# A change to a kernel

A Trainium2 kernel in raw Bass. Each change is traced through the code before it is run; then its result is given, and at the end why.

## The inputs

From the reference program:

~~~python
kernel_name = 'mk_vit_tower_d1_tok_img1024_r4_acc035'
~~~

The reference program's inputs, by name, type and shape:

~~~text
x: float32 [64, 3, 96, 96]
L0_tok_W1: float32 [768, 256]
L0_tok_b1: float32 [256]
L0_tok_W2: float32 [256, 256]
L0_tok_b2: float32 [256]
L0_attn_q_w: float32 [256, 256]
L0_attn_q_b: float32 [256]
L0_attn_k_w: float32 [256, 256]
L0_attn_k_b: float32 [256]
L0_attn_v_w: float32 [256, 256]
L0_attn_v_b: float32 [256]
L0_attn_o_w: float32 [256, 256]
L0_attn_o_b: float32 [256]
L0_ffn_task_ids: int32 [4]
L0_ffn_gw1: float32 [256, 512]
L0_ffn_gb1: float32 [512]
L0_ffn_gw2: float32 [512, 8]
L0_ffn_gb2: float32 [8]
L0_ffn_We1: float32 [8, 256, 512]
L0_ffn_be1: float32 [8, 512]
L0_ffn_We2: float32 [8, 512, 256]
L0_ffn_be2: float32 [8, 256]
L0_ffn_Ws1: float32 [256, 512]
L0_ffn_bs1: float32 [512]
L0_ffn_Ws2: float32 [512, 256]
L0_ffn_bs2: float32 [256]
~~~

## The kernel

This version passes the check below. Parts that the changes do not touch are left out, as marked.

~~~python
import concourse.bass as bass
from concourse import mybir
from contextlib import ExitStack
F32 = mybir.dt.float32
BF16 = mybir.dt.bfloat16
I32 = mybir.dt.int32
U32 = mybir.dt.uint32
ALU = mybir.AluOpType
ACT = mybir.ActivationFunctionType
AX = mybir.AxisListType
ds = bass.ds
P = 128
IMAGES, SEQ = 64, 36
D = 256
CD = D // P
KP = 768 // P
H, DH = 16, 16
HC = H // CD
HID = 512
CH = HID // P
E = 8
T = IMAGES * SEQ
NG = 3 * SEQ
GROUPS = -(-IMAGES // 3)
NL = T - (GROUPS - 1) * NG
ROW = D + 2
REGION = T + P
DUMMY = E * REGION
TILES = 2 * T // P + E - 1
EPS = 1e-5
QUART = 4
C_ID = 0
C_MASK = C_ID + P
C_HEAD = C_MASK + NG
C_TRI = C_HEAD + HC
C_IOTA = C_TRI + P
C_BASE = C_IOTA + E
C_LT = C_BASE + E
C_J = C_LT + E * E
C_TOK = C_J + TILES * E
C_PADT = C_TOK + GROUPS
C_VALID = C_PADT + 1
C_N = C_VALID + 1
CHOOSE = 4
ROUTE = 17
VGAP = P - DH
class Group:
    def __init__(self, turns, turn, r, count):
        self.turns, self.turn, self.r = turns, turn, r
        self.g = turn * turns + r
        self.par = r % 2
        known = isinstance(self.g, int)
        self.exists = not known or 0 <= self.g < count
        self.n = NL if known and self.g == GROUPS - 1 else NG
    def use(self, slots):
        return self.turn * (self.turns // slots) + self.r // slots + 1
def wait(engine, semaphore, value):
    if isinstance(value, int) and value <= 0:
        return
    engine.wait_ge(semaphore, value)
def wait_alone(engine, semaphore, value):
    if isinstance(value, int) and value <= 0:
        return
    engine.wait_ge(semaphore, value)
    if not isinstance(value, int):
        engine.nop(nofuse=True)
def pipeline(engine, step, depth, count=GROUPS, turns=2):
    start = -(-(depth + 2) // turns) * turns
    stop = (count - 1) // turns * turns
    def run(turn, u):
        step(lambda s: Group(turns, turn + (u - s) // turns, (u - s) % turns, count))
    for t in range(start):
        run(t // turns, t % turns)
    with engine.Fori(start // turns, stop // turns) as turn:
        for u in range(turns):
            run(turn, u)
    for t in range(stop, count + depth):
        run(t // turns, t % turns)
def spread(ap, shape):
    return ap.unsqueeze(1).broadcast_to(shape)
def spread_in(ap, shape):
    return ap.unsqueeze(2).broadcast_to(shape)
def vit_kernel(nc, a):
    ctx = ExitStack()
    with ctx:
        def sb(name, shape, dt=F32):
            return ctx.enter_context(nc.sbuf_tensor(name, shape, dt))
        def sem(name):
            return ctx.enter_context(nc.semaphore(name))
        const = sb("const", [P, C_N])
# ... lines 91 to 98 left out
        wqk = sb("wqk", [P, CD, 2 * D])
# ... lines 100 to 106 left out
        b1c, qkbc = cols[:, 0:CD], cols[:, CD:3 * CD]
# ... lines 108 to 112 left out
        resid = sb("resid", [P, GROUPS * D])
# ... lines 114 to 133 left out
        def pair(*shape):
            return [piece(*shape), piece(*shape)]
# ... lines 136 to 140 left out
        q_t = pair(CD, NG)
# ... lines 142 to 150 left out
        xn_t = sb("xn_t", [P, CD, NG])
        k_t = sb("k_t", [P, CD, NG])
# ... lines 153 to 173 left out
        before = [batch(E) for i in range(2)]
# ... lines 175 to 185 left out
        counts, ntile, start_t, end_t = (tf[:, i * E:(i + 1) * E] for i in range(4))
        wt = tf[:, 4 * E:5 * E]
        tb = [tf[:, 8 * E + i * TILES * E:8 * E + (i + 1) * TILES * E].rearrange("p (j e) -> p j e", e=E)
              for i in range(5)]
        table_f = sb("table_f", [1, 3 * TILES])
        table = sb("table", [1, 2 * TILES], I32)
        count_i = sb("count_i", [1, 2 * E], I32)
        lt_tmp = sb("lt_tmp", [1, E * E])
        left = [0]
        def late(*shape):
            n = shape[0] * (shape[1] if len(shape) > 1 else 1)
            v = routed[:, left[0]:left[0] + n]
            left[0] += n
            assert left[0] <= GROUPS * D
            return v if len(shape) == 1 else v.rearrange("p (c n) -> p c n", c=shape[0])
# ... lines 201 to 209 left out
        bank = [ctx.enter_context(nc.psum_tensor(f"bank{i}", [P, 512], F32)) for i in range(8)]
        def view(b, c, n):
            return bank[b][:, 0:c * NG].rearrange("p (c n) -> p c n", n=NG)[:, :, 0:n]
        S = {name: sem(name) for name in """
# ... lines 214 to 227 left out
        def _(sp):
            def load(dst, src, s, n=16):
                sp.dma_start(dst, src).then_inc(S[s], 16)
# ... lines 231 to 250 left out
            def step(at):
                G = at(0)
                if isinstance(G.g, int) and G.g < 2:
                    return
                load_patch(G)
# ... lines 256 to 278 left out
            def tile_load(j, u):
                r = sp.value_load(table[0:1, ds(j, 1)], min_val=0, max_val=DUMMY)
                wait(sp, S["xet_done"], j - 3)
                wait(sp, S["meta_done"], j - 3)
                sp.dma_start(xe[u], a["slots"][ds(r, P), :]).then_inc(S[f"xe{u}_in"], 16)
            for j in range(4):
                tile_load(j, j)
# ... lines 286 to 288 left out
            for j in range(TILES // 4 * 4, TILES):
                tile_load(j, j % 4)
            sp.wait_ge(S["added"], 16 * TILES)
        @block.tensor
        def _(pe):
# ... lines 294 to 303 left out
            def token(G):
                n = G.n
                pe.wait_ge(S["silu_done"], G.g + 1)
                wait(pe, S["v_ready"], G.g)
                for c in range(CD):
                    last = mm(bank[5][0:n, 0:D], silu[:, c, 0:n], w2[:, c, :], start=c == 0, stop=c == CD - 1)
                last.then_inc(S["tok_done"], 1)
            def norm1_t(G):
                n = G.n
                pe.wait_ge(S["ln1_done"], G.g + 1)
                for c in range(CD):
                    last = nc.tensor.transpose(bank[4][:, c * NG:c * NG + n], xn[0:n, c * P:(c + 1) * P],
                                               ident[0:n, 0:n])
                last.then_inc(S["t1_done"], 1)
            def qkv(G):
                n = G.n
                pe.wait_ge(S["xnt_ready"], G.g + 1)
                wait(pe, S["k_ready"], G.g)
                wait(pe, S["xn2t_ready"], G.g - 1)
                for m in range(2 * CD):
                    for k in range(CD):
                        last = mm(bank[6][:, m * NG:m * NG + n], wqk[:, k, m * P:(m + 1) * P], xn_t[:, k, 0:n],
                                  start=k == 0, stop=k == CD - 1)
                last.then_inc(S["qk_done"], 1)
                wait(pe, S["rt_ready"], G.g)
                for k in range(CD):
                    last = mm(bank[5][0:n, 0:D], xn_t[:, k, 0:n], wv[:, k, :], start=k == 0, stop=k == CD - 1)
                last.then_inc(S["v_done"], 1)
            def scores(G):
                n = G.n
                pe.wait_ge(S["q_ready"], G.g + 1)
                pe.wait_ge(S["km_ready"], G.g + 1)
                for j in range(H // QUART):
                    wait(pe, S["probt_ready"], (G.g - 1) * 4 + j + 1)
                    o = view(j, QUART, n)[0:n]
                    c = j * QUART // HC
                    mm(o, q_t[G.par][:, c, 0:n], km[G.par][:, j * QUART:(j + 1) * QUART, 0:n], start=True, stop=False)
                    m = spread(mask_bf[0:n, 0:n], [n, QUART, n])
                    mm(o, ident_bf[0:n, 0:n], m, start=False, stop=True).then_inc(S["score_done"], 1)
            def probs_t(G):
                n = G.n
                for j in range(H // QUART):
                    pe.wait_ge(S["exp_done"], G.g * 4 + j + 1)
                    for i in range(QUART):
                        last = nc.tensor.transpose(bank[j][0:n, i * NG:i * NG + n], prob[0:n, j * QUART + i, 0:n],
                                                   ident[0:n, 0:n])
                    last.then_inc(S["pt_done"], 1)
            def values(G):
                n = G.n
                pe.wait_ge(S["probt_ready"], G.g * 4 + 4)
                pe.wait_ge(S["v_ready"], G.g + 1)
                wait(pe, S["x1_done"], G.g)
                for h in range(H):
                    at = VGAP + h * P - DH * (h % HC)
                    c = h // HC
                    last = mm(bank[7][:, c * NG:c * NG + n], v_wide[G.par][0:n, at:at + P], prob_t[0:n, h, 0:n],
                              start=h % HC == 0, stop=h % HC == HC - 1)
                last.then_inc(S["pv_done"], 1)
            def sums_t(G):
                n = G.n
                pe.wait_ge(S["rsum_done"], G.g * 3 + 3)
                nxt = min(G.g + 2, GROUPS) if isinstance(G.g, int) else G.g + 2
                pe.wait_ge(S["ln1_done"], nxt)
                for c in range(CD):
                    last = nc.tensor.transpose(bank[5][:, c * NG:c * NG + n],
                                               rsum_w[0:n, c * HC:(c + 1) * HC, :].rearrange("p h d -> p (h d)"),
                                               ident[0:n, 0:n])
                last.then_inc(S["rt_done"], 1)
            def project(G):
                n = G.n
                pe.wait_ge(S["attt_ready"], G.g + 1)
                for c in range(CD):
                    last = mm(bank[7][0:n, 0:D], att_t[:, c, 0:n], wo[:, c, :], start=c == 0, stop=c == CD - 1)
                last.then_inc(S["o_done"], 1)
            def norm2_t(G):
                n = G.n
                pe.wait_ge(S["ln2_done"], G.g + 1)
                nxt = min(G.g + 2, GROUPS) if isinstance(G.g, int) else G.g + 2
                pe.wait_ge(S["k_ready"], nxt)
                wait(pe, S["xn2t_ready"], G.g)
                for c in range(CD):
                    last = nc.tensor.transpose(bank[6][:, c * NG:c * NG + n], xn2[0:n, c * P:(c + 1) * P],
                                               ident[0:n, 0:n])
                last.then_inc(S["t3_done"], 1)
            def step_a(at):
                new, mid, old = at(0), at(1), at(2)
                if new.exists:
                    embed(new)
                if mid.exists:
                    scores(mid)
                if new.exists:
                    token(new)
                if old.exists:
                    project(old)
                if mid.exists:
                    probs_t(mid)
                if new.exists:
                    norm1_t(new)
                if mid.exists:
                    values(mid)
                if old.exists:
                    norm2_t(old)
                if mid.exists:
                    sums_t(mid)
                if new.exists:
                    qkv(new)
            for s in "w1_in const_in w2_in wqk_in wv_in wo_in".split():
# ... lines 411 to 413 left out
            def route_hidden(G):
                n = G.n
                wait(pe, S["gelu_done"], G.g - 1)
                for m in range(CH):
                    for k in range(CD):
                        last = mm(bank[G.par][:, m * NG:m * NG + n], gw1[:, k, m * P:(m + 1) * P],
                                  xn2t_all[:, k, ds(G.g * NG, n)], start=k == 0, stop=k == CD - 1)
                last.then_inc(S["gh_done"], 1)
            def route_logits(G):
                n = G.n
                pe.wait_ge(S["gelu_done"], G.g + 1)
                wait(pe, S["logit_out"], G.g - 1)
                for c in range(CH):
                    last = mm(bank[2 + G.par][0:E, 0:n], gw2[:, c, :], gh[G.par][:, c, 0:n], start=c == 0,
                              stop=c == CH - 1)
                last.then_inc(S["logit_done"], 1)
            def logits_t(G):
                n = G.n
                wait(pe, S["choose"], (G.g - 2) * CHOOSE + 1)
                wait_alone(pe, S["logit_out"], G.g + 1)
                nc.tensor.transpose(bank[4 + G.par][0:n, 0:E], logit_t[G.par][:, 0:n], ident[0:E, 0:E]).then_inc(
                    S["logitt_done"], 1)
            def step_b(at):
                new, mid, old = at(0), at(1), at(2)
                if new.exists:
                    route_hidden(new)
                if mid.exists:
                    route_logits(mid)
                if old.exists:
                    logits_t(old)
# ... lines 444 to 448 left out
            def rank():
                pe.wait_ge(S["route"], 11)
                ranks = bank[6][0:NG, 0:GROUPS * E]
                mm(ranks, tri[0:NG, 0:NG], chosen[0:NG].rearrange("p g e -> p (g e)"), start=True, stop=False)
                mm(ranks, ones[0:NG, 0:NG], before[1][0:NG].rearrange("p g e -> p (g e)"), start=False,
                   stop=True).then_inc(S["rank_done"], 1)
                mm(bank[7][0:1, 0:E], ones[0:NG, 0:1], count_all[0:NG, :], start=True, stop=True).then_inc(
                    S["totals_done"], 1)
            def shared_hidden(G):
                n = G.n
                wait(pe, S["shgelu_done"], G.g - 1)
                for m in range(CH):
                    for k in range(CD):
                        last = mm(bank[G.par][:, m * NG:m * NG + n], ws1[:, k, m * P:(m + 1) * P],
                                  xn2t_all[:, k, ds(G.g * NG, n)], start=k == 0, stop=k == CD - 1)
                last.then_inc(S["sh_done"], 1)
            def shared_out(G):
                n = G.n
                pe.wait_ge(S["shgelu_done"], G.g + 1)
                wait(pe, S["acc_ready"], G.g - 1)
                for c in range(CH):
                    last = mm(bank[4 + G.par][0:n, 0:D], gh[G.par][:, c, 0:n], ws2[:, c, :],
                              start=c == 0, stop=c == CH - 1)
                last.then_inc(S["so_done"], 1)
            def step_c(at):
                if at(0).exists:
                    shared_hidden(at(0))
                if at(1).exists:
                    shared_out(at(1))
                if isinstance(at(0).g, int) and at(0).g == 2:
                    rank()
# ... lines 480 to 489 left out
            def expert_of(G):
                return pe.value_load(table[0:1, ds(G.g + TILES, 1)], min_val=0, max_val=E - 1)
            def rows_t(G):
                u4 = G.r
                wait(pe, S["xet_ready"], G.g - 1)
                pe.wait_ge(S[f"xe{u4}_in"], 16 * G.use(4))
                for c in range(CD):
                    last = nc.tensor.transpose(bank[G.par][:, c * P:(c + 1) * P], xe[u4][:, c * P:(c + 1) * P],
                                               ident[:, :])
                last.then_inc(S["xet_done"], 1)
            def up(G):
                e = expert_of(G)
                pe.wait_ge(S["xet_ready"], G.g + 1)
                wait(pe, S["epre_done"], G.g - 1)
                for k in range(CD):
                    last = mm(bank[2 + G.par][:, :], xe_t[G.par][:, k, :], we1[:, ds(e * (CD * HID) + k * HID, HID)],
                              start=k == 0, stop=k == CD - 1)
                last.then_inc(S["eh_done"], 1)
            def hidden_t(G):
                pe.wait_ge(S["egelu_done"], G.g + 1)
                wait(pe, S["eht_ready"], G.g - 1)
                for c in range(CH):
                    last = nc.tensor.transpose(bank[4 + G.par][:, c * P:(c + 1) * P], ehid[G.par][:, c * P:(c + 1) * P],
                                               ident[:, :])
                last.then_inc(S["eht_done"], 1)
# ... lines 515 to 522 left out
            def step_d(at):
                if at(1).exists:
                    up(at(1))
                if at(0).exists:
                    rows_t(at(0))
                if at(3).exists:
                    down(at(3))
                if at(2).exists:
                    hidden_t(at(2))
            pipeline(pe, step_d, 3, TILES, 4)
        @block.scalar
        def _(act):
            def act_tanh(G):
                wait(act, S["silu_done"], G.g)
                act.wait_ge(S["pre_done"], G.g + 1)
                nc.scalar.activation(tanh_h[:, :, 0:G.n], pre[:, :, 0:G.n], ACT.Tanh, scale=0.5).then_inc(
                    S["tanh_done"], 1)
            def act_rt(G):
                act.wait_ge(S["rt_done"], G.g + 1)
                nc.scalar.copy(rsum_t[:, :, 0:G.n], view(5, CD, G.n)).then_inc(S["rt_ready"], 1)
            def act_exp(G, j):
                n = G.n
                act.wait_ge(S["diff_done"], G.g * 4 + j + 1)
                wait(act, S["pt_done"], (G.g - 1) * 4 + j + 1)
                wait(act, S["rsum_done"], (G.g - 1) * 3 + 1)
                nc.scalar.activation(prob[0:n, j * QUART:(j + 1) * QUART, 0:n], diff[j % 2][0:n, :, 0:n], ACT.Exp,
                                     scale=DH ** -0.5).then_inc(S["exp_done"], 1)
            def act_probt(G, j):
                n = G.n
                act.wait_ge(S["pt_done"], G.g * 4 + j + 1)
                wait(act, S["pv_done"], G.g)
                nc.scalar.copy(prob_t[0:n, j * QUART:(j + 1) * QUART, 0:n], view(j, QUART, n)[0:n]).then_inc(
                    S["probt_ready"], 1)
            def act_xnt(G):
                act.wait_ge(S["t1_done"], G.g + 1)
                nc.scalar.copy(xn_t[:, :, 0:G.n], view(4, CD, G.n)).then_inc(S["xnt_ready"], 1)
            def act_xn2t(G):
                act.wait_ge(S["t3_done"], G.g + 1)
                nc.scalar.copy(xn2t_all[:, :, ds(G.g * NG, G.n)], view(6, CD, G.n)).then_inc(S["xn2t_ready"], 1)
            def act_qk(G):
                n = G.n
                act.wait_ge(S["qk_done"], G.g + 1)
                for c in range(CD):
                    last = nc.scalar.activation(q_t[G.par][:, c, 0:n], bank[6][:, c * NG:c * NG + n], ACT.Identity,
                                                bias=qkbc[:, c:c + 1])
                last.then_inc(S["q_ready"], 1)
                wait(act, S["km_ready"], G.g)
                for c in range(CD):
                    m = CD + c
                    last = nc.scalar.activation(k_t[:, c, 0:n], bank[6][:, m * NG:m * NG + n], ACT.Identity,
                                                bias=qkbc[:, m:m + 1])
                last.then_inc(S["k_ready"], 1)
            def step_a(at):
                new, mid, old = at(0), at(1), at(2)
                if new.exists:
                    act_tanh(new)
                if mid.exists:
                    act_exp(mid, 0)
                    act_exp(mid, 1)
                    act_exp(mid, 2)
                    act_probt(mid, 0)
                    act_exp(mid, 3)
                    act_probt(mid, 1)
                    act_probt(mid, 2)
                    act_probt(mid, 3)
                if new.exists:
                    act_xnt(new)
                if old.exists:
                    act_xn2t(old)
                if mid.exists:
                    act_rt(mid)
                if new.exists:
                    act_qk(new)
            act.wait_ge(S["cols_in"], 16)
            pipeline(act, step_a, 2)
            def act_gelu(G):
                n = G.n
                act.wait_ge(S["gh_done"], G.g + 1)
                wait(act, S["logit_done"], G.g - 1)
                for m in range(CH):
                    last = nc.scalar.activation(gh[G.par][:, m, 0:n], bank[G.par][:, m * NG:m * NG + n], ACT.Gelu,
                                                bias=gb1c[:, m:m + 1])
                last.then_inc(S["gelu_done"], 1)
            def step_b(at):
                if at(0).exists:
                    act_gelu(at(0))
            pipeline(act, step_b, 2)
            act.wait_ge(S["route"], 10)
            nc.scalar.activation(num[0:NG], num[0:NG], ACT.Tanh, scale=0.5).then_inc(S["htanh_done"], 1)
            def act_shared(G):
# ... lines 613 to 620 left out
            def acc_store(G):
                act.wait_ge(S["acc_ready"], G.g + 1)
                act.dma_start(a["acc"][ds(G.g * NG, G.n), :], resid[0:G.n, ds(G.g * D, D)]).then_inc(S["acc_in"], 16)
            def step_c(at):
                if at(0).exists:
                    act_shared(at(0))
                if at(2).exists:
                    acc_store(at(2))
            pipeline(act, step_c, 2)
            def act_rows(G):
                act.wait_ge(S["xet_done"], G.g + 1)
                nc.scalar.copy(xe_t[G.par][:, :, :], bank[G.par][:, 0:D].rearrange("p (c n) -> p c n", c=CD)).then_inc(
                    S["xet_ready"], 1)
            def act_egelu(G):
                act.wait_ge(S["epre_done"], G.g + 1)
                wait(act, S["eht_done"], G.g - 1)
                nc.scalar.activation(ehid[G.par][:, :], epre[:, :], ACT.Gelu_apprx_tanh).then_inc(S["egelu_done"], 1)
            def step_d(at):
                if at(0).exists:
                    act_rows(at(0))
                if at(1).exists:
                    act_egelu(at(1))
            pipeline(act, step_d, 3, TILES, 4)
        @block.vector
        def _(dve):
            V = nc.vector
# ... lines 647 to 664 left out
            def softmax(G, j):
                n = G.n
                dve.wait_ge(S["score_done"], G.g * 4 + j + 1)
                s = view(j, QUART, n)[0:n]
                wait(dve, S["diff_done"], G.g * 4 + j)
                V.reduce_max(smax[0:n, :], s, AX.X).then_inc(S["smax_done"], 1)
                dve.wait_ge(S["smax_done"], G.g * 4 + j + 1)
                wait(dve, S["exp_done"], G.g * 4 + j - 1)
                V.tensor_tensor(diff[j % 2][0:n, :, 0:n], s, spread_in(smax[0:n, :], [n, QUART, n]),
                                ALU.subtract).then_inc(S["diff_done"], 1)
            def dve_token(G):
                n = G.n
                dve.wait_ge(S["tok_done"], G.g + 1)
                wait(dve, S["base_done"], G.g)
                V.tensor_tensor(tok[0:n, :], bank[5][0:n, 0:D], b2r[0:n, :], ALU.add).then_inc(S["ln1_stat"], 1)
                wait_alone(dve, S["ln1_stat"], G.g * 3 + 1)
                V.bn_stats(stat[0:n, 0, :], tok[0:n, :]).then_inc(S["ln1_stat"], 1)
                wait_alone(dve, S["ln1_stat"], G.g * 3 + 2)
                V.bn_aggr(mv[0:n, 0, :], stat[0:n, 0:1, :]).then_inc(S["ln1_stat"], 1)
            def dve_norm1(G):
                n = G.n
                dve.wait_ge(S["ln1_rstd"], G.g * 2 + 2)
                wait(dve, S["t1_done"], G.g)
                V.tensor_scalar(xn[0:n, :], tok[0:n, :], mv[0:n, 0, 0:1], rstd[0:n, 0, :], ALU.subtract,
                                ALU.mult).then_inc(S["ln1_done"], 1)
            def dve_residual(G):
                n = G.n
                r = resid[0:n, ds(G.g * D, D)]
                dve.wait_ge(S["o_done"], G.g + 1)
                dve.wait_ge(S["base_done"], G.g + 1)
                V.tensor_tensor(r, bank[7][0:n, 0:D], r, ALU.add).then_inc(S["x1_done"], 1)
                wait_alone(dve, S["x1_done"], G.g + 1)
                V.bn_stats(stat[0:n, 1, :], r).then_inc(S["ln2_stat"], 1)
                wait_alone(dve, S["ln2_stat"], G.g * 2 + 1)
                V.bn_aggr(mv[0:n, 1, :], stat[0:n, 1:2, :]).then_inc(S["ln2_stat"], 1)
            def dve_norm2(G):
                n = G.n
                dve.wait_ge(S["ln2_rstd"], G.g * 2 + 2)
                wait(dve, S["t3_done"], G.g)
                wait(dve, S["routed_ready"], G.g)
                V.tensor_scalar(xn2[0:n, :], resid[0:n, ds(G.g * D, D)], mv[0:n, 1, 0:1], rstd[0:n, 1, :],
                                ALU.subtract, ALU.mult).then_inc(S["ln2_done"], 1)
            def dve_sums(G):
                n = G.n
                r = S["rsum_done"]
                dve.wait_ge(S["exp_done"], G.g * 4 + 4)
                V.reduce_sum(rsum[0:n, :], prob[0:n, :, 0:n], AX.X).then_inc(r, 1)
                dve.wait_ge(r, G.g * 3 + 1)
                V.reciprocal(rsum[0:n, :], rsum[0:n, :]).then_inc(r, 1)
                dve.wait_ge(r, G.g * 3 + 2)
                wait(dve, S["rt_done"], G.g)
                V.tensor_copy(rsum_w[0:n, :, :], spread_in(rsum[0:n, :], [n, H, DH])).then_inc(r, 1)
            def dve_attention(G):
                n = G.n
                dve.wait_ge(S["pv_done"], G.g + 1)
                dve.wait_ge(S["rt_ready"], G.g + 1)
                wait(dve, S["o_done"], G.g)
                V.tensor_tensor(att_t[:, :, 0:n], view(7, CD, n), rsum_t[:, :, 0:n], ALU.mult).then_inc(
                    S["attt_ready"], 1)
            def dve_values(G):
                n = G.n
                dve.wait_ge(S["v_done"], G.g + 1)
                dst = v_wide[G.par][0:n, VGAP:].rearrange("p (h d) -> p h d", d=P)[:, :, 0:DH]
                V.tensor_tensor(dst, bank[5][0:n, 0:D].rearrange("p (h d) -> p h d", d=DH),
                                vbr[0:n, :].rearrange("p (h d) -> p h d", d=DH), ALU.add).then_inc(S["v_ready"], 1)
            def step_a(at):
                new, mid, old = at(0), at(1), at(2)
                if new.exists:
                    dve_silu(new)
                if mid.exists:
                    softmax(mid, 0)
                    softmax(mid, 1)
                    softmax(mid, 2)
                if new.exists:
                    dve_token(new)
                if mid.exists:
                    softmax(mid, 3)
                if new.exists:
                    dve_norm1(new)
                if old.exists:
                    dve_residual(old)
                if mid.exists:
                    dve_sums(mid)
                if old.exists:
                    dve_norm2(old)
                if mid.exists:
                    dve_attention(mid)
                if new.exists:
                    dve_values(new)
# ... lines 754 to 757 left out
            def dve_logits(G):
                wait(dve, S["logitt_done"], G.g - 1)
                dve.wait_ge(S["logit_done"], G.g + 1)
                V.tensor_scalar(logit_t[G.par][:, 0:G.n], bank[2 + G.par][0:E, 0:G.n], gb2c, None, ALU.add).then_inc(
                    S["logit_out"], 1)
            def choose(G):
# ... lines 764 to 774 left out
            def of_group(x, width, G):
                return x[0:G.n].rearrange("p g e -> p (g e)")[:, ds(G.g * width, width)]
            def step_b(at):
                if at(1).exists:
                    dve_logits(at(1))
                if at(2).exists:
                    choose(at(2))
            dve.wait_ge(S["pv_done"], GROUPS)
            V.memset(top[:, GROUPS - 1, :], 0.0)
            V.memset(topf[:, GROUPS - 1, :], 0.0).then_inc(S["prep_dve"], 1)
            dve.wait_ge(S["prep_dve"], 2)
            pipeline(dve, step_b, 2)
            rt = S["route"]
            nth = [0]
            def after(instruction):
                nth[0] += 1
                instruction.then_inc(rt, 1)
                dve.wait_ge(rt, nth[0])
# ... lines 793 to 816 left out
            after(V.reciprocal(a2(gsum), a2(gsum)))
            after(V.tensor_tensor(gates[0:NG], a2(num)[:, :, 0:2], a2(gsum).broadcast_to([NG, GROUPS, 2]), ALU.mult))
            assert nth[0] == ROUTE, nth[0]
            dve.wait_ge(S["rank_done"], 1)
            after(V.tensor_tensor(a2(place_of), bank[6][0:NG, 0:GROUPS * E].rearrange("p (g e) -> p g e", e=E),
                                  spread(const[0:NG, C_BASE:C_BASE + E], [NG, GROUPS, E]), ALU.add))
            after(V.tensor_tensor(a2(hot_place), a2(hot), a2(place_of).unsqueeze(2).broadcast_to(four), ALU.mult))
            after(V.reduce_sum(slot_f[0:NG, :], a2(hot_place).rearrange("p g k e -> p (g k) e"), AX.X))
            st = S["table_steps"]
            done = [0]
            def then(instruction):
                done[0] += 1
                instruction.then_inc(st, 1)
                dve.wait_ge(st, done[0])
            def by_expert(x):
                return spread(x, [1, TILES, E])
            dve.wait_ge(S["totals_done"], 1)
            then(V.tensor_copy(counts, bank[7][0:1, 0:E]))
            then(V.tensor_copy(count_i[:, 0:E], counts))
            then(V.tensor_scalar(wt, counts, float(P - 1), None, ALU.add))
            then(V.tensor_copy(count_i[:, E:2 * E], wt))
            then(V.tensor_scalar(count_i[:, E:2 * E], count_i[:, E:2 * E], 7, None, ALU.logical_shift_right))
            then(V.tensor_copy(ntile, count_i[:, E:2 * E]))
            ltv = lt_tmp[:, :].rearrange("p (a b) -> p a b", b=E)
            then(V.tensor_tensor(ltv, const[0:1, C_LT:C_LT + E * E].rearrange("p (a b) -> p a b", b=E),
                                 spread(ntile, [1, E, E]), ALU.mult))
            then(V.reduce_sum(start_t, ltv, AX.X))
            then(V.tensor_tensor(end_t, start_t, ntile, ALU.add))
            then(V.scalar_tensor_tensor(out=wt, in0=start_t, scalar=-float(P), in1=const[0:1, C_BASE:C_BASE + E],
                                        op0=ALU.mult, op1=ALU.add))
            jv = const[0:1, C_J:C_J + TILES * E].rearrange("p (j e) -> p j e", e=E)
            then(V.tensor_tensor(tb[0], jv, by_expert(start_t), ALU.is_ge))
            then(V.tensor_tensor(tb[1], jv, by_expert(end_t), ALU.is_lt))
            then(V.tensor_tensor(tb[0], tb[0], tb[1], ALU.mult))
            then(V.scalar_tensor_tensor(out=tb[2], in0=jv, scalar=float(P), in1=by_expert(wt), op0=ALU.mult,
                                        op1=ALU.add))
            then(V.tensor_tensor(tb[3], tb[0], tb[2], ALU.mult))
            then(V.tensor_tensor(tb[4], tb[0], by_expert(const[0:1, C_IOTA:C_IOTA + E]), ALU.mult))
            then(V.reduce_sum(table_f[:, 0:TILES], tb[3], AX.X))
            then(V.reduce_sum(table_f[:, TILES:2 * TILES], tb[4], AX.X))
            then(V.reduce_sum(table_f[:, 2 * TILES:], tb[0], AX.X))
            then(V.tensor_scalar(table_f[:, 2 * TILES:], table_f[:, 2 * TILES:], -float(DUMMY), float(DUMMY),
                                 ALU.mult, ALU.add))
            then(V.tensor_tensor(table_f[:, 0:TILES], table_f[:, 0:TILES], table_f[:, 2 * TILES:], ALU.add))
            V.tensor_copy(table[:, :], table_f[:, 0:2 * TILES]).then_inc(S["tabled"], 1)
            def dve_shared(G):
                n = G.n
                r = resid[0:n, ds(G.g * D, D)]
                dve.wait_ge(S["so_done"], G.g + 1)
                V.tensor_tensor(r, bank[4 + G.par][0:n, 0:D], r, ALU.add).then_inc(S["acc_ready"], 1)
            def build(G):
                n = G.n
                st = S["sent_steps"]
                wait(dve, S[f"scatter{G.par}"], (G.use(2) - 1) * 32)
                for k in range(2):
                    out = sent[k][G.par]
                    V.tensor_copy(out[0:n, 0:D], routed[0:n, ds(G.g * D, D)])
                    V.tensor_copy(out[0:n, D:D + 1], const[0:n, ds(G.g + C_TOK, 1)])
                    V.tensor_copy(out[0:n, D + 1:D + 2],
                                  gates[0:n].rearrange("p g k -> p (g k)")[:, ds(G.g * 2 + k, 1)])
                V.tensor_copy(slot_i[G.par][0:n, :], slot_f[0:n, ds(G.g * 2, 2)]).then_inc(S["sent_ready"], 1)
            def step_c(at):
                if at(0).exists:
                    build(at(0))
                if at(1).exists:
                    dve_shared(at(1))
            dve.wait_ge(S["routed_ready"], GROUPS)
            dve.wait_ge(S["pool_steps"], GROUPS)
            pipeline(dve, step_c, 1)
            def expert_of(G):
                return dve.value_load(table[0:1, ds(G.g + TILES, 1)], min_val=0, max_val=E - 1)
            def dve_epre(G):
                e = expert_of(G)
                dve.wait_ge(S["eh_done"], G.g + 1)
                wait(dve, S["egelu_done"], G.g)
                V.tensor_tensor(epre[:, :], bank[2 + G.par][:, :], be1r[:, ds(e * HID, HID)], ALU.add).then_inc(
                    S["epre_done"], 1)
            def dve_eht(G):
                dve.wait_ge(S["eht_done"], G.g + 1)
                V.tensor_copy(ehid_t[G.par][:, :, :],
                              bank[4 + G.par][:, :].rearrange("p (c n) -> p c n", c=CH)).then_inc(S["eht_ready"], 1)
            def dve_meta(G):
                dve.wait_ge(S[f"xe{G.r}_in"], 16 * G.use(4))
                wait(dve, S["added"], (G.g - 3) * 16)
                V.tensor_copy(etok[G.r][:, :], xe[G.r][:, D:D + 1])
                V.tensor_copy(egate[G.r][:, :], xe[G.r][:, D + 1:D + 2]).then_inc(S["meta_done"], 1)
            def dve_ey(G):
                e = expert_of(G)
                dve.wait_ge(S["ey_done"], G.g + 1)
                dve.wait_ge(S["meta_done"], G.g + 1)
                V.tensor_tensor(ey[:, :], bank[6 + G.par][:, 0:D], be2r[:, ds(e * D, D)], ALU.add).then_inc(
                    S["ey_steps"], 1)
                wait(dve, S["added"], (G.g - 1) * 16)
                dve.wait_ge(S["ey_steps"], G.g * 2 + 1)
                V.tensor_scalar(eout[G.par][:, :], ey[:, :], egate[G.r][:, :], None, ALU.mult).then_inc(
                    S["ey_steps"], 1)
            def step_d(at):
                if at(0).exists:
                    dve_meta(at(0))
                if at(1).exists:
                    dve_epre(at(1))
                if at(3).exists:
                    dve_ey(at(3))
                if at(2).exists:
                    dve_eht(at(2))
            dve.wait_ge(S["late_in"], 48)
            pipeline(dve, step_d, 3, TILES, 4)
        @block.gpsimd
        def _(pool):
            G_ = nc.gpsimd
# ... lines 927 to 931 left out
            pool.wait_ge(S["prep_steps"], 1)
            G_.tensor_copy(pad[:, D:D + 1], const[:, C_PADT:C_PADT + 1]).then_inc(S["pad_set"], 1)
            pool.wait_ge(S["rows_in"], 16)
            def pool_rstd(G, i, stat_sem, steps, rstd_sem):
                n = G.n
                wait_alone(pool, S[stat_sem], (G.g + 1) * steps)
                G_.tensor_scalar(rstd[0:n, i, :], mv[0:n, i, 1:2], EPS, None, ALU.add).then_inc(S[rstd_sem], 1)
                pool.wait_ge(S[rstd_sem], G.g * 2 + 1)
                G_.tensor_tensor(rstd[0:n, i, :], rstd[0:n, i, :], expo[0:n, :], ALU.pow).then_inc(S[rstd_sem], 1)
            def pool_base(G):
                n = G.n
                G_.tensor_tensor(resid[0:n, ds(G.g * D, D)], tok[0:n, :], obr[0:n, :], ALU.add).then_inc(
                    S["base_done"], 1)
            def pool_keep(G):
                n = G.n
                r = resid[0:n, ds(G.g * D, D)]
                wait_alone(pool, S["ln2_done"], G.g + 1)
                G_.tensor_copy(routed[0:n, ds(G.g * D, D)], xn2[0:n, :]).then_inc(S["routed_ready"], 1)
                G_.tensor_tensor(r, r, bs2r[0:n, :], ALU.add).then_inc(S["pool_steps"], 1)
            def pool_keys(G):
                n = G.n
                pool.wait_ge(S["k_ready"], G.g + 1)
                for c in range(CD):
                    last = G_.tensor_tensor(km[G.par][:, c * HC:(c + 1) * HC, 0:n],
                                            spread(k_t[:, c, 0:n], [P, HC, n]),
                                            spread_in(const[:, C_HEAD:C_HEAD + HC], [P, HC, n]), ALU.mult)
                last.then_inc(S["km_ready"], 1)
            def step_a(at):
                new, old = at(0), at(2)
                if new.exists:
                    pool_rstd(new, 0, "ln1_stat", 3, "ln1_rstd")
                    pool_base(new)
                if old.exists:
                    pool_rstd(old, 1, "ln2_stat", 2, "ln2_rstd")
                    pool_keep(old)
                if new.exists:
                    pool_keys(new)
            pipeline(pool, step_a, 2)
            def send(G):
                n = G.n
                wait_alone(pool, S["sent_ready"], G.g + 1)
                for k in range(2):
                    G_.indirect_dma_start(
                        out=a["slots"], out_offset=bass.IndirectOffsetOnAxis(ap=slot_i[G.par][0:n, k:k + 1], axis=0),
                        in_=sent[k][G.par][0:n, :], in_offset=None).then_inc(S[f"scatter{G.par}"], 16)
            def step_c(at):
                if at(0).exists:
                    send(at(0))
            pipeline(pool, step_c, 1)
            def add_rows(G):
                pool.wait_ge(S["ey_steps"], (G.g + 1) * 2)
                wait_alone(pool, S["added"], G.g * 16)
                G_.indirect_dma_start(
                    out=a["acc"], out_offset=bass.IndirectOffsetOnAxis(ap=etok[G.r][:, 0:1], axis=0),
                    in_=eout[G.par][:, :], in_offset=None, compute_op=ALU.add).then_inc(S["added"], 16)
            def step_d(at):
                if at(3).exists:
                    add_rows(at(3))
            pool.wait_ge(S["acc_in"], 16 * (GROUPS + 1))
            pipeline(pool, step_d, 3, TILES, 4)
            pool.wait_ge(S["added"], 16 * TILES)
def constants():
    import numpy as np
# ... lines 995 to 1011 left out
def kernel(**inputs):
# ... lines 1013 to 1016 left out
    C, G, PS = 3, 6, 16
    def chunks(w):
        return np.ascontiguousarray(w.reshape(-1, P, w.shape[-1]).transpose(1, 0, 2))
# ... lines 1020 to 1046 left out
    a = {k[3:]: nc.dram_tensor(k, v.shape, F32, kind="ExternalInput").ap() for k, v in arrays.items()}
    a["slots"] = nc.dram_tensor("slots", [DUMMY + P, ROW], F32, kind="Internal").ap()
    a["acc"] = nc.dram_tensor("out_acc", [T + P, D], F32, kind="ExternalOutput").ap()
# ... lines 1050 to 1053 left out
~~~

## The check

Each version is built for the chip and then run in the instruction-level simulator with its race detector on. The run must end, and the outputs must be finite and agree with the reference within bounds. A version can fail by a data race, a semaphore race, a deadlock, NaN or inf, wrong values, a read of memory that it has not written, or a refusal by the build. The simulator fills memory that was never written with NaN and refuses most reads of bytes that still belong to an earlier tile.

## Change 1, to the kernel above

~~~diff
--- before.py
+++ after.py
@@ -318,13 +318,14 @@
             def qkv(G):
                 n = G.n
                 pe.wait_ge(S["xnt_ready"], G.g + 1)
-                wait(pe, S["k_ready"], G.g)
+                wait(pe, S["q_ready"], G.g)
                 wait(pe, S["xn2t_ready"], G.g - 1)
-                for m in range(2 * CD):
-                    for k in range(CD):
-                        last = mm(bank[6][:, m * NG:m * NG + n], wqk[:, k, m * P:(m + 1) * P], xn_t[:, k, 0:n],
-                                  start=k == 0, stop=k == CD - 1)
-                last.then_inc(S["qk_done"], 1)
+                for half in (range(CD, 2 * CD), range(CD)):
+                    for m in half:
+                        for k in range(CD):
+                            last = mm(bank[6][:, m * NG:m * NG + n], wqk[:, k, m * P:(m + 1) * P], xn_t[:, k, 0:n],
+                                      start=k == 0, stop=k == CD - 1)
+                    last.then_inc(S["qk_done"], 1)
                 wait(pe, S["rt_ready"], G.g)
                 for k in range(CD):
                     last = mm(bank[5][0:n, 0:D], xn_t[:, k, 0:n], wv[:, k, :], start=k == 0, stop=k == CD - 1)
@@ -332,8 +333,8 @@
             def scores(G):
                 n = G.n
                 pe.wait_ge(S["q_ready"], G.g + 1)
-                pe.wait_ge(S["km_ready"], G.g + 1)
                 for j in range(H // QUART):
+                    pe.wait_ge(S["km_ready"], G.g * CD + j * QUART // HC + 1)
                     wait(pe, S["probt_ready"], (G.g - 1) * 4 + j + 1)
                     o = view(j, QUART, n)[0:n]
                     c = j * QUART // HC
@@ -348,17 +349,18 @@
                         last = nc.tensor.transpose(bank[j][0:n, i * NG:i * NG + n], prob[0:n, j * QUART + i, 0:n],
                                                    ident[0:n, 0:n])
                     last.then_inc(S["pt_done"], 1)
-            def values(G):
-                n = G.n
-                pe.wait_ge(S["probt_ready"], G.g * 4 + 4)
+            def values(G, c):
+                n = G.n
                 pe.wait_ge(S["v_ready"], G.g + 1)
                 wait(pe, S["x1_done"], G.g)
-                for h in range(H):
+                for h in range(c * HC, (c + 1) * HC):
+                    if h % QUART == 0:
+                        pe.wait_ge(S["probt_ready"], G.g * 4 + h // QUART + 1)
                     at = VGAP + h * P - DH * (h % HC)
-                    c = h // HC
                     last = mm(bank[7][:, c * NG:c * NG + n], v_wide[G.par][0:n, at:at + P], prob_t[0:n, h, 0:n],
                               start=h % HC == 0, stop=h % HC == HC - 1)
-                last.then_inc(S["pv_done"], 1)
+                if c == CD - 1:
+                    last.then_inc(S["pv_done"], 1)
             def sums_t(G):
                 n = G.n
                 pe.wait_ge(S["rsum_done"], G.g * 3 + 3)
@@ -379,7 +381,7 @@
                 n = G.n
                 pe.wait_ge(S["ln2_done"], G.g + 1)
                 nxt = min(G.g + 2, GROUPS) if isinstance(G.g, int) else G.g + 2
-                pe.wait_ge(S["k_ready"], nxt)
+                pe.wait_ge(S["q_ready"], nxt)
                 wait(pe, S["xn2t_ready"], G.g)
                 for c in range(CD):
                     last = nc.tensor.transpose(bank[6][:, c * NG:c * NG + n], xn2[0:n, c * P:(c + 1) * P],
@@ -397,13 +399,14 @@
                     project(old)
                 if mid.exists:
                     probs_t(mid)
+                if mid.exists:
+                    values(mid, 0)
                 if new.exists:
                     norm1_t(new)
-                if mid.exists:
-                    values(mid)
                 if old.exists:
                     norm2_t(old)
                 if mid.exists:
+                    values(mid, 1)
                     sums_t(mid)
                 if new.exists:
                     qkv(new)
@@ -561,17 +564,14 @@
                 nc.scalar.copy(xn2t_all[:, :, ds(G.g * NG, G.n)], view(6, CD, G.n)).then_inc(S["xn2t_ready"], 1)
             def act_qk(G):
                 n = G.n
-                act.wait_ge(S["qk_done"], G.g + 1)
-                for c in range(CD):
-                    last = nc.scalar.activation(q_t[G.par][:, c, 0:n], bank[6][:, c * NG:c * NG + n], ACT.Identity,
-                                                bias=qkbc[:, c:c + 1])
-                last.then_inc(S["q_ready"], 1)
-                wait(act, S["km_ready"], G.g)
-                for c in range(CD):
-                    m = CD + c
-                    last = nc.scalar.activation(k_t[:, c, 0:n], bank[6][:, m * NG:m * NG + n], ACT.Identity,
-                                                bias=qkbc[:, m:m + 1])
-                last.then_inc(S["k_ready"], 1)
+                wait(act, S["km_ready"], G.g * CD)
+                for i, (dst, at, name) in enumerate(((k_t, CD, "k_ready"), (q_t[G.par], 0, "q_ready"))):
+                    act.wait_ge(S["qk_done"], G.g * 2 + i + 1)
+                    for c in range(CD):
+                        m = at + c
+                        last = nc.scalar.activation(dst[:, c, 0:n], bank[6][:, m * NG:m * NG + n], ACT.Identity,
+                                                    bias=qkbc[:, m:m + 1])
+                    last.then_inc(S[name], 1)
             def step_a(at):
                 new, mid, old = at(0), at(1), at(2)
                 if new.exists:
@@ -735,18 +735,17 @@
                     softmax(mid, 0)
                     softmax(mid, 1)
                     softmax(mid, 2)
+                    softmax(mid, 3)
                 if new.exists:
                     dve_token(new)
-                if mid.exists:
-                    softmax(mid, 3)
+                if old.exists:
+                    dve_residual(old)
                 if new.exists:
                     dve_norm1(new)
                 if old.exists:
-                    dve_residual(old)
+                    dve_norm2(old)
                 if mid.exists:
                     dve_sums(mid)
-                if old.exists:
-                    dve_norm2(old)
                 if mid.exists:
                     dve_attention(mid)
                 if new.exists:
@@ -784,6 +783,11 @@
             V.memset(topf[:, GROUPS - 1, :], 0.0).then_inc(S["prep_dve"], 1)
             dve.wait_ge(S["prep_dve"], 2)
             pipeline(dve, step_b, 2)
+            def dve_shared(G):
+                n = G.n
+                r = resid[0:n, ds(G.g * D, D)]
+                dve.wait_ge(S["so_done"], G.g + 1)
+                V.tensor_tensor(r, bank[4 + G.par][0:n, 0:D], r, ALU.add).then_inc(S["acc_ready"], 1)
             rt = S["route"]
             nth = [0]
             def after(instruction):
@@ -817,6 +821,10 @@
             after(V.reciprocal(a2(gsum), a2(gsum)))
             after(V.tensor_tensor(gates[0:NG], a2(num)[:, :, 0:2], a2(gsum).broadcast_to([NG, GROUPS, 2]), ALU.mult))
             assert nth[0] == ROUTE, nth[0]
+            dve.wait_ge(S["routed_ready"], GROUPS)
+            dve.wait_ge(S["pool_steps"], GROUPS)
+            for g in range(2):
+                dve_shared(Group(2, 0, g, GROUPS))
             dve.wait_ge(S["rank_done"], 1)
             after(V.tensor_tensor(a2(place_of), bank[6][0:NG, 0:GROUPS * E].rearrange("p (g e) -> p g e", e=E),
                                   spread(const[0:NG, C_BASE:C_BASE + E], [NG, GROUPS, E]), ALU.add))
@@ -830,40 +838,37 @@
                 dve.wait_ge(st, done[0])
             def by_expert(x):
                 return spread(x, [1, TILES, E])
-            dve.wait_ge(S["totals_done"], 1)
-            then(V.tensor_copy(counts, bank[7][0:1, 0:E]))
-            then(V.tensor_copy(count_i[:, 0:E], counts))
-            then(V.tensor_scalar(wt, counts, float(P - 1), None, ALU.add))
-            then(V.tensor_copy(count_i[:, E:2 * E], wt))
-            then(V.tensor_scalar(count_i[:, E:2 * E], count_i[:, E:2 * E], 7, None, ALU.logical_shift_right))
-            then(V.tensor_copy(ntile, count_i[:, E:2 * E]))
-            ltv = lt_tmp[:, :].rearrange("p (a b) -> p a b", b=E)
-            then(V.tensor_tensor(ltv, const[0:1, C_LT:C_LT + E * E].rearrange("p (a b) -> p a b", b=E),
-                                 spread(ntile, [1, E, E]), ALU.mult))
-            then(V.reduce_sum(start_t, ltv, AX.X))
-            then(V.tensor_tensor(end_t, start_t, ntile, ALU.add))
-            then(V.scalar_tensor_tensor(out=wt, in0=start_t, scalar=-float(P), in1=const[0:1, C_BASE:C_BASE + E],
-                                        op0=ALU.mult, op1=ALU.add))
-            jv = const[0:1, C_J:C_J + TILES * E].rearrange("p (j e) -> p j e", e=E)
-            then(V.tensor_tensor(tb[0], jv, by_expert(start_t), ALU.is_ge))
-            then(V.tensor_tensor(tb[1], jv, by_expert(end_t), ALU.is_lt))
-            then(V.tensor_tensor(tb[0], tb[0], tb[1], ALU.mult))
-            then(V.scalar_tensor_tensor(out=tb[2], in0=jv, scalar=float(P), in1=by_expert(wt), op0=ALU.mult,
-                                        op1=ALU.add))
-            then(V.tensor_tensor(tb[3], tb[0], tb[2], ALU.mult))
-            then(V.tensor_tensor(tb[4], tb[0], by_expert(const[0:1, C_IOTA:C_IOTA + E]), ALU.mult))
-            then(V.reduce_sum(table_f[:, 0:TILES], tb[3], AX.X))
-            then(V.reduce_sum(table_f[:, TILES:2 * TILES], tb[4], AX.X))
-            then(V.reduce_sum(table_f[:, 2 * TILES:], tb[0], AX.X))
-            then(V.tensor_scalar(table_f[:, 2 * TILES:], table_f[:, 2 * TILES:], -float(DUMMY), float(DUMMY),
-                                 ALU.mult, ALU.add))
-            then(V.tensor_tensor(table_f[:, 0:TILES], table_f[:, 0:TILES], table_f[:, 2 * TILES:], ALU.add))
-            V.tensor_copy(table[:, :], table_f[:, 0:2 * TILES]).then_inc(S["tabled"], 1)
-            def dve_shared(G):
-                n = G.n
-                r = resid[0:n, ds(G.g * D, D)]
-                dve.wait_ge(S["so_done"], G.g + 1)
-                V.tensor_tensor(r, bank[4 + G.par][0:n, 0:D], r, ALU.add).then_inc(S["acc_ready"], 1)
+            def table_first():
+                dve.wait_ge(S["totals_done"], 1)
+                then(V.tensor_copy(counts, bank[7][0:1, 0:E]))
+                then(V.tensor_copy(count_i[:, 0:E], counts))
+                then(V.tensor_scalar(wt, counts, float(P - 1), None, ALU.add))
+                then(V.tensor_copy(count_i[:, E:2 * E], wt))
+                then(V.tensor_scalar(count_i[:, E:2 * E], count_i[:, E:2 * E], 7, None, ALU.logical_shift_right))
+                then(V.tensor_copy(ntile, count_i[:, E:2 * E]))
+                ltv = lt_tmp[:, :].rearrange("p (a b) -> p a b", b=E)
+                then(V.tensor_tensor(ltv, const[0:1, C_LT:C_LT + E * E].rearrange("p (a b) -> p a b", b=E),
+                                     spread(ntile, [1, E, E]), ALU.mult))
+                then(V.reduce_sum(start_t, ltv, AX.X))
+                then(V.tensor_tensor(end_t, start_t, ntile, ALU.add))
+                then(V.scalar_tensor_tensor(out=wt, in0=start_t, scalar=-float(P), in1=const[0:1, C_BASE:C_BASE + E],
+                                            op0=ALU.mult, op1=ALU.add))
+            def table_rest():
+                jv = const[0:1, C_J:C_J + TILES * E].rearrange("p (j e) -> p j e", e=E)
+                then(V.tensor_tensor(tb[0], jv, by_expert(start_t), ALU.is_ge))
+                then(V.tensor_tensor(tb[1], jv, by_expert(end_t), ALU.is_lt))
+                then(V.tensor_tensor(tb[0], tb[0], tb[1], ALU.mult))
+                then(V.scalar_tensor_tensor(out=tb[2], in0=jv, scalar=float(P), in1=by_expert(wt), op0=ALU.mult,
+                                            op1=ALU.add))
+                then(V.tensor_tensor(tb[3], tb[0], tb[2], ALU.mult))
+                then(V.tensor_tensor(tb[4], tb[0], by_expert(const[0:1, C_IOTA:C_IOTA + E]), ALU.mult))
+                then(V.reduce_sum(table_f[:, 0:TILES], tb[3], AX.X))
+                then(V.reduce_sum(table_f[:, TILES:2 * TILES], tb[4], AX.X))
+                then(V.reduce_sum(table_f[:, 2 * TILES:], tb[0], AX.X))
+                then(V.tensor_scalar(table_f[:, 2 * TILES:], table_f[:, 2 * TILES:], -float(DUMMY), float(DUMMY),
+                                     ALU.mult, ALU.add))
+                then(V.tensor_tensor(table_f[:, 0:TILES], table_f[:, 0:TILES], table_f[:, 2 * TILES:], ALU.add))
+                V.tensor_copy(table[:, :], table_f[:, 0:2 * TILES]).then_inc(S["tabled"], 1)
             def build(G):
                 n = G.n
                 st = S["sent_steps"]
@@ -878,10 +883,12 @@
             def step_c(at):
                 if at(0).exists:
                     build(at(0))
-                if at(1).exists:
+                if at(1).exists and not (isinstance(at(1).g, int) and at(1).g < 2):
                     dve_shared(at(1))
-            dve.wait_ge(S["routed_ready"], GROUPS)
-            dve.wait_ge(S["pool_steps"], GROUPS)
+                if isinstance(at(0).g, int) and at(0).g == 2:
+                    table_first()
+                if isinstance(at(0).g, int) and at(0).g == 3:
+                    table_rest()
             pipeline(dve, step_c, 1)
             def expert_of(G):
                 return dve.value_load(table[0:1, ds(G.g + TILES, 1)], min_val=0, max_val=E - 1)
@@ -911,14 +918,14 @@
                 V.tensor_scalar(eout[G.par][:, :], ey[:, :], egate[G.r][:, :], None, ALU.mult).then_inc(
                     S["ey_steps"], 1)
             def step_d(at):
+                if at(3).exists:
+                    dve_eht(at(3))
                 if at(0).exists:
                     dve_meta(at(0))
                 if at(1).exists:
                     dve_epre(at(1))
                 if at(3).exists:
                     dve_ey(at(3))
-                if at(2).exists:
-                    dve_eht(at(2))
             dve.wait_ge(S["late_in"], 48)
             pipeline(dve, step_d, 3, TILES, 4)
         @block.gpsimd
@@ -955,14 +962,16 @@
                     last = G_.tensor_tensor(km[G.par][:, c * HC:(c + 1) * HC, 0:n],
                                             spread(k_t[:, c, 0:n], [P, HC, n]),
                                             spread_in(const[:, C_HEAD:C_HEAD + HC], [P, HC, n]), ALU.mult)
-                last.then_inc(S["km_ready"], 1)
+                    last.then_inc(S["km_ready"], 1)
             def step_a(at):
                 new, old = at(0), at(2)
                 if new.exists:
                     pool_rstd(new, 0, "ln1_stat", 3, "ln1_rstd")
+                if old.exists:
+                    pool_rstd(old, 1, "ln2_stat", 2, "ln2_rstd")
+                if new.exists:
                     pool_base(new)
                 if old.exists:
-                    pool_rstd(old, 1, "ln2_stat", 2, "ln2_rstd")
                     pool_keep(old)
                 if new.exists:
                     pool_keys(new)
~~~

### Trace

1. The hunks, in order.
 - `qkv`: wait changes from `k_ready` to `q_ready`; bank 6 is filled K half first, then Q half; `qk_done` goes from 1 to 2 per group.
 - `scores`: the `km_ready` wait moves into the j loop, scaled by CD.
 - `values(G, c)`: split by c; bank 7; per-quarter `probt_ready` waits; `pv_done` only at c = 1.
 - `norm2_t`: `k_ready` becomes `q_ready`; bank 6.
 - PE `step_a`: `values(mid, 0)` before `norm1_t`, `values(mid, 1)` after `norm2_t`.
 - `act_qk`: K copied first after `qk_done` 2g+1, Q after 2g+2; `k_t`, `q_t`, bank 6.
 - DVE `step_a`: `softmax(mid, 3)`, `dve_residual`, `dve_norm2` move earlier.
 - `dve_shared` defined earlier and run for g = 0, 1 before the `rank_done` wait; `routed_ready` and `pool_steps` waits move with it.
 - Table code split into `table_first` and `table_rest`, called in `step_c` at g = 2 and 3.
 - DVE `step_d`: `dve_eht(at(3))` placed first instead of `dve_eht(at(2))`.
 - `pool_keys`: `km_ready` raised per c. Pool `step_a`: `rstd2(old)` before `pool_base(new)`.

2. Counts in the attention phase. CD = 2, HC = 8, QUART = 4. `scores(g)` waits for `km_ready` at 2g+1 for j = 0, 1 and 2g+2 for j = 2, 3. The heads read are j*4..j*4+3, so j = 0, 1 use c = 0 and j = 2, 3 use c = 1. `wait(act, S["km_ready"], G.g * CD)` means both halves of g-1 have read `k_t`. The counts agree for g = 0 (1, 2), g = 10 (21, 22) and g = 21 (43, 44). `qk_done` reaches 2g+1 and 2g+2, which match `G.g * 2 + i + 1`.

3. Reuse of bank 6 between groups. `qkv(g)` waits `q_ready` >= g. ACT now reads K, then Q, and `q_ready` is raised by the last Q activation; ACT is a strict FIFO, so the K reads started earlier in the same queue. `norm2_t(old)` waits for `q_ready` at old+2 = mid+1, raised in the previous step. Across groups the bank is handed over.

4. Reuse of bank 6 inside one group. PE issues, for g:
 - K half: `for m in half` with m = 2, 3, columns 216 to 431, then `last.then_inc(S["qk_done"], 1)` makes 2g+1.
 - Q half: m = 0, 1, columns 0 to 215, then `qk_done` = 2g+2.
 
 Between the halves PE has no wait. ACT does `act.wait_ge(S["qk_done"], G.g * 2 + i + 1)` with i = 0, that is 2g+1, and then reads `bank[6][:, m * NG:m * NG + n]` for m = 2, 3. Question: can the read of the K columns overlap the write of the Q columns? The bytes are disjoint, but bank 6 is `[P, 512]` F32, 2 KiB per partition, exactly one bank. Both accesses cover all 128 partitions, so all four quadrants are shared. The Trainium skill's PSUM page says that TensorE writing and ScalarE reading one bank and quadrant at once raises a collision, even at disjoint columns, and that guarding must be by bank × quadrant.

5. Could another edge keep them apart? For g = 0, ACT's other wait is `wait(act, S["km_ready"], 0)`, which is skipped. The remaining wait is `qk_done` >= 1, which is met when the K half ends. PE then has four matmuls (m = 0, 1 with k = 0, 1) to run into bank 6, and none waits for ACT. For g = 10, `km_ready` >= 20 comes from Pool's work for group 9 and orders nothing against PE's Q half. For g = 21 the shape changes to n = 2304 - 21*108 = 36, with the same missing edge. In the old code the only `qk_done` followed all four m, so ACT read bank 6 after every write of the group. This removed guarantee is real: PE write against ACT read in one bank, unordered, in every group.

6. Deadlock check of `step_a`. PE: embed, scores, token, project, probs_t, values 0, norm1_t, norm2_t, values 1, sums_t, qkv. `values(mid, 0)` needs `x1_done` >= mid.g, from `dve_residual(old)`; DVE reaches it after softmax 0..3 and `dve_token(new)`, whose `tok_done` PE has already issued. `dve_residual` needs `o_done`, also earlier on PE. `softmax(mid, 3)` needs `exp_done` 4g+2, which ACT gives before needing diff 3. `dve_norm2(old)` needs `ln2_rstd`; Pool reaches it after `rstd1(new)`, which only needs `dve_token`. `sums_t` needs `rsum_done`, after norm2 on DVE. No cycle appears in the printed lines.

7. Split `values`. c = 0 uses heads 0..7 and waits for `probt_ready` 4g+1, 4g+2; c = 1 waits 4g+3, 4g+4. The c = 0 accumulation has its start and stop before c = 1 starts, so the later clear of the bank's bits harms no open sum. `prob_t` is overwritten only after `pv_done`, raised after c = 1. `v_wide[par]` is rewritten only after the `v_done` of g+2, behind both halves on PE. Bank 7 was released by `x1_done`.

8. Pool move. `pool_base(new)` still follows `rstd1(new)`, whose `ln1_stat` wait of 3(g+1) covers the write of `tok`; `dve_token(new+1)` waits `base_done` >= new+1. `km[par]` is rewritten after `k_ready`, behind the K half of g, which PE runs after `scores(g-2)`. Both close.

9. Shared and table phase. `dve_shared` for 0 and 1 needs `so_done` 2; PE issues `shared_out(1)` in step 2 before `rank()`, and `shared_hidden(2)` needs only the first `shgelu_done` (`act_shared` is left out). `pipeline(dve, step_c, 1)` has start = 4, so g = 2 and g = 3 are Python integers at t = 2 and 3 and each table half is emitted once, in order. Groups 0 and 1 are skipped at t = 1, 2, so `acc_ready` still totals 22. Phase c on PE writes banks 0, 1, 4, 5 besides rank's 6 and 7, so the later read of bank 7 is intact.

10. Expert phase, TILES = 43. `hidden_t(G)` runs in PE step G+2 and needs `eht_ready` >= G-1; `dve_eht(G)` now runs first in DVE step G+3. `hidden_t(G)` therefore needs `dve_eht(G-2)`, in DVE step G+1. `ehid_t[par]` was last read by `down(G-2)`; `dve_ey(G-1)` in the preceding DVE step waited for `ey_done` G, which covers it. `down` itself is left out. No fault shows.

11. Weighing. Deadlock, stale data and count errors find no support in the printed lines. The fault met first is bank 6: from group 0, ACT's K activation is released by `qk_done` = 1 while PE goes straight on with the Q half into the same bank and quadrants. With ACT otherwise idle at that point, overlap is the expected schedule. The columns differ, so wrong values in the simulator are less likely than a report of the conflict. The forecast is a data race in the form of a PSUM bank conflict.

Verdict before the run: it fails with a data race (chance of passing: 12 in 100).

### Result

The version failed with a data race.

~~~text
PsumBankConflict: PSUM bank conflict (core 0): Activation READ(bank6) and the earlier PE WRITE(bank6) both use PSUM bank 6, partitions 0-31, and nothing orders them: the earlier instruction is PE instruction #24 and engine Activation is only synchronized with PE instructions through #20.
Prior Instruction I-482 :  PE Matmult out=[dt.float32@bank6_set+108:[[512, 128], [1, 108]]] in=[dt.float32@xn_t_set+108:[[216, 128], [1, 108]], dt.float32@wqk_set+640:[[1024, 128], [1, 128]]] start_tensor_calc=False stop_tensor_calc=True tile_size=(128, 128) tile_position=(0, 0)  update:S[qk_done]++1
Current Instruction I-2967 : ACT Activation wait:S[qk_done]>=1 out=[dt.float32@k_t_set:[[216, 128], [1, 108]]] in=[dt.float32@bank6_set+216:[[512, 128], [1, 108]], dt.float32@cols_set+4:[[15, 128], [1, 1]], 1, 0] func=ActivationFunctionType.Identity 
~~~

## Trying a fix

Steps 4 and 5 found it. The PE write at `bank6_set+108` is m = 1, the end of group 0's Q half; the Activation read at `bank6_set+216` is m = 2, released by `qk_done` >= 1. Making the Q half wait for `k_ready` restores the order and keeps K's early copy.

~~~diff
--- before.py
+++ after.py
@@ -322,4 +322,6 @@
                 wait(pe, S["xn2t_ready"], G.g - 1)
                 for half in (range(CD, 2 * CD), range(CD)):
+                    if half[0] == 0:
+                        pe.wait_ge(S["k_ready"], G.g + 1)
                     for m in half:
                         for k in range(CD):
~~~

`k_ready` at g+1 follows both K reads, so the Q writes cannot meet them; Q's reads already follow `qk_done` 2g+2. The new wait could deadlock, but ACT needs only `sums_t` and earlier PE work, and `km_ready` 2g comes from Pool's previous step. No count changes. The remaining risk is a hidden fault in the moved table code or in left-out lines, such as storage shared by `tf` and the `sent` buffers. Chance of passing: 83 in 100.

The patched version passed the check.

The run confirms that the K reads and Q writes of bank 6 are now ordered; the patched version was not run on a chip. The patch cures the fault and gives up the overlap of ACT's K reads with the Q matmuls. Raising ACT's first `qk_done` wait to 2g+2 would also do. "ACT needs only" is false: ahead of `act_qk`, its queue also waits for DVE's `diff_done`, and for `pre_done`, which no printed line raises.

## Why change 1 failed

The deciding rule, from the Trainium skill's PSUM page, is that two engines must be kept apart per bank × 32-partition quadrant, even at disjoint columns. Before the change, one `qk_done` after all four m protected these lines.

A chip would be harmed where the accesses overlap: the page reports error 1004, with mostly wrong data in colliding reads. That is not run here.

The trace in hindsight. Steps 4 and 5 decided it, and they hold. The failing run confirms the missing edge but does not settle the deadlock, table and expert checks of steps 6 to 10. The patched version keeps all those other changes and passed, which agrees with those steps. Steps 9 and 10 rested partly on left-out lines, `act_shared` and `down`, and the trace said so.

To carry over. When one completion signal over a PSUM bank is split so that a reader starts earlier, check whether the writer still has work for that bank and quadrant. Disjoint columns do not separate two engines; a wait that puts one access after the other, on the writer's side or the reader's, does, and so does a different bank or quadrant.
